# A change to a kernel

A Trainium2 kernel in raw Bass. Each change is traced through the code before it is run; then its result is given, and at the end why.

## The inputs

From the reference program:

~~~python
kernel_name = 'mk_xattn_ffn_d1_seqx_r4_db1f3e'
~~~

The reference program's inputs, by name, type and shape:

~~~text
x: float32 [32, 112, 512]
ctx_2048: float32 [32, 375, 512]
L0_xattn_q_w: float32 [512, 512]
L0_xattn_q_b: float32 [512]
L0_xattn_k_w: float32 [512, 512]
L0_xattn_k_b: float32 [512]
L0_xattn_v_w: float32 [512, 512]
L0_xattn_v_b: float32 [512]
L0_xattn_k_img_w: float32 [512, 512]
L0_xattn_k_img_b: float32 [512]
L0_xattn_v_img_w: float32 [512, 512]
L0_xattn_v_img_b: float32 [512]
L0_xattn_o_w: float32 [512, 512]
L0_xattn_o_b: float32 [512]
L0_xattn_norm_q_w: float32 [512]
L0_xattn_norm_k_w: float32 [512]
L0_xattn_norm_k_img_w: float32 [512]
L0_ffn_w_router: float32 [512]
L0_ffn_wq: float32 [512, 2048]
L0_ffn_bq: float32 [2048]
L0_ffn_wk: float32 [512, 1024]
L0_ffn_bk: float32 [1024]
L0_ffn_wv: float32 [512, 1024]
L0_ffn_bv: float32 [1024]
L0_ffn_wo: float32 [2048, 512]
L0_ffn_w_gate: float32 [512, 2048]
L0_ffn_w_up: float32 [512, 2048]
L0_ffn_w_down: float32 [2048, 512]
L0_ffn_ln1_w: float32 [512]
L0_ffn_ln2_w: float32 [512]
~~~

## The kernel

This version passes the check below. Parts that the changes do not touch are left out, as marked.

~~~python
from contextlib import ExitStack
import concourse.bass as bass
from concourse import mybir
ACT = mybir.ActivationFunctionType
ALU = mybir.AluOpType
AX = mybir.AxisListType
F32 = mybir.dt.float32
F32R = mybir.dt.float32r
BF16 = mybir.dt.bfloat16
B, L, D = 32, 112, 512
IMG, CTX = 257, 375
TXT = CTX - IMG
NH, HD = 16, 32
P = 128
KC = D // P
# ... lines 16 to 21 left out
CTXC = TXT + IMG_MAIN
TOK_ROWS = (L, TXT, P, P)
KEY_AT = (None, 0, TAIL + 1, TAIL + 1 + P)
LN_EPS, RMS_EPS = 1e-5, 1e-6
SCALE = HD ** -0.5
CTX_PARTS = (slice(0, TXT), slice(TXT, CTXC))
CHUNKS = [(0, CHUNK_C), (CHUNK_C, P), (CHUNK_C + P, P)]
TOPK = max(1, int(L * 0.125))
S = B * TOPK
NC = S // L
BPC = B // NC
FH, FKV, FD = 16, 8, 128
FF = 2048
FC = FF // P
FSCALE = FD ** -0.5
HALF = FD // 2
# ... lines 38 to 40 left out
def build(nc, t, out):
    with ExitStack() as ctx:
        def sb(name, shape, dt=F32):
            return ctx.enter_context(nc.sbuf_tensor(name, shape, dt))
        def sem(name):
            return ctx.enter_context(nc.semaphore(name))
        ps = ctx.enter_context(nc.psum_tensor("ps", [P, 8, 512], F32))
        bank0, bank1 = ps[:, 0, :], ps[:, 1, :]
        vtail_dram = nc.dram_tensor("vtail_dram", (B, D), F32, kind="Internal").ap()
        xh_dram = nc.dram_tensor("xh_dram", (B * L, 2 * D), F32, kind="Internal").ap()
        score_dram = nc.dram_tensor("score_dram", (B, L), F32, kind="Internal").ap()
        ident = sb("ident", [P, P])
        ln_eps = sb("ln_eps", [P, 1])
        rms_eps = sb("rms_eps", [P, 1])
        neg_half = sb("neg_half", [P, 1])
        wr = sb("wr", [L, D])
        rank = sb("rank", [L, B])
        later = sb("later", [L, L], BF16)
        slot_far = sb("slot_far", [L, TOPK])
        token_no = sb("token_no", [L, 1])
        token_base = sb("token_base", [L, NC])
        phase1 = ExitStack()
        def p1(name, shape, dt=F32):
            return phase1.enter_context(nc.sbuf_tensor(name, shape, dt))
        W = ["k", "q", "k_img", "v_img", "v", "o"]
        w_hi, w_lo = {}, {}
        for w in W:
            w_hi[w] = p1(f"w_{w}_hi", [P, KC, D], F32R)
            w_lo[w] = p1(f"w_{w}_lo", [P, KC, D], F32R)
# ... lines 70 to 73 left out
        q_bias, k_bias, ki_bias = (p1(n, [P, D]) for n in ("q_bias", "k_bias", "ki_bias"))
        w_txt = p1("w_txt", [P, D])
        w_img = p1("w_img", [P, D])
        out_bias = p1("out_bias", [L, D])
# ... lines 78 to 83 left out
        x_in = p1("x_in", [L, D])
# ... lines 85 to 92 left out
        proj = p1("proj", [P, 4, D + 1])
        nq_row = proj[:, 3, 0:D]
        sq_junk = p1("sq_junk", [P, D + 1], BF16)
# ... lines 96 to 101 left out
        v_txt = p1("v_txt", [CHUNK_C, D])
        v_last = p1("v_last", [CHUNK_C, D])
        v_a = p1("v_a", [P, D])
        v_b = p1("v_b", [P, D])
# ... lines 106 to 115 left out
        stage = prob_flat[:, 0:4 * D].rearrange("p (a n) -> p a n", a=2)
        vbias_cols = prob_flat[:, 4 * D:4 * D + KC * L].rearrange("p (c l) -> p c l", c=KC)
        ctx_tail = prob_flat[:, 4 * D + KC * L:4 * D + KC * (L + B)].rearrange("p (c b) -> p c b", c=KC)
# ... lines 119 to 121 left out
        o_space = p1("o_space", [P, D])
# ... lines 123 to 126 left out
        xh = p1("xh", [L, 2, D])
# ... lines 128 to 132 left out
        out_sb = p1("out_sb", [L, D])
# ... lines 134 to 139 left out
        ring_lo = [sb(f"ring_lo{j}", [P, 4 * FF], F32R) for j in range(3)]
        def parts(rings):
            whole = [r[:].rearrange("p (c n) -> p c n", c=KC) for r in rings]
            half = [rings[1][:, 2 * FF * e:2 * FF * (e + 1)].rearrange("p (c n) -> p c n", c=KC) for e in range(2)]
            return whole[0], half[0], half[1], whole[0], whole[1], rings[2][:].rearrange("p (c n) -> p c n", c=FC)
# ... lines 145 to 148 left out
        fvec = sb("fvec", [P, FH + FKV + 2 * KC])
        bv_row = sb("bv_row", [L, FKV * FD])
        tok = sb("tok", [L, NC], mybir.dt.int32)
        xh_sel = sb("xh_sel", [L, NC, 2, D])
        sel_score = sb("sel_score", [L, NC])
        gate_e = sb("gate_e", [L, NC])
        gate = sb("gate", [L, NC])
        keep = xh_sel[:, :, 0, :]
        sums = sb("sums", [L, NC])
        rstd = sb("rstd", [L, NC])
        under_hT = ExitStack()
        over_hT = under_hT.enter_context(nc.sbuf_tensor("over_hT", [P, KC, S], F32))
        under_hT.close()
        hT_hi = sb("hT_hi", [P, KC, S], F32R)
        over_normed = ExitStack()
        hT_lo = over_normed.enter_context(nc.sbuf_tensor("hT_lo", [P, KC, S], F32R))
        over_normed.close()
        normed = sb("normed", [L, NC, D])
        cos = sb("cos", [P, S])
        sin = sb("sin", [P, S])
        topk = ExitStack()
        def tk(name, shape, dt=F32):
            return topk.enter_context(nc.sbuf_tensor(name, shape, dt))
        chosen = tk("chosen", [L, B], BF16)
        before = tk("before", [L, B])
# ... lines 174 to 178 left out
        qT = qk.enter_context(nc.sbuf_tensor("qT", [P, FH, S], F32))
        kT = qk.enter_context(nc.sbuf_tensor("kT", [P, FKV, S], F32))
        qk.close()
        attnT = qT
        mlp = ExitStack()
        m_prod = mlp.enter_context(nc.sbuf_tensor("m_prod", [P, 2, S], F32))
        m_hi = mlp.enter_context(nc.sbuf_tensor("m_hi", [P, 2, S], F32R))
        m_lo = mlp.enter_context(nc.sbuf_tensor("m_lo", [P, 2, S], F32R))
        down_hi = mlp.enter_context(nc.sbuf_tensor("down_hi", [P, 3, D], F32R))
        mlp.enter_context(nc.sbuf_tensor("mlp_gap", [P, FH * S - 6 * S - 3 * D], F32))
        gate_up_hi = mlp.enter_context(nc.sbuf_tensor("gate_up_hi", [P, 3, 2, KC, P], F32R))
        mlp.close()
        sb("qk_space", [P, (FH + FKV) * S])
        over_vals = ExitStack()
        head_hi = over_vals.enter_context(nc.sbuf_tensor("head_hi", [P, 4, KC, FD], F32R))
        over_vals.close()
# ... lines 195 to 209 stand in the diff
        piece_hi, piece_lo = sem("piece_hi"), sem("piece_lo")
        vecs_ready = sem("vecs_ready")
        pro_full, pro_done, vtail_stored = sem("pro_full"), sem("pro_done"), sem("vtail_stored")
        ctx_loaded, ctx_hi_done, ctx_lo_done = sem("ctx_loaded"), sem("ctx_hi_done"), sem("ctx_lo_done")
        x_loaded, ln1_step, ln1_fixed = sem("x_loaded"), sem("ln1_step"), sem("ln1_fixed")
        xn_ready, xT_hi_done = sem("xn_ready"), sem("xT_hi_done")
        b0_full, b0_done, b1_full, b1_done = sem("b0_full"), sem("b0_done"), sem("b1_full"), sem("b1_done")
        xT_full, xT_lo_done = sem("xT_full"), sem("xT_lo_done")
        sq_done, rms_inv, q_scaled = sem("sq_done"), sem("rms_inv"), sem("q_scaled")
        scaled, turned, k_hi_done, kq_done = sem("scaled"), sem("turned"), sem("k_hi_done"), sem("kq_done")
        tail_step, tail_scaled, tail_turned = sem("tail_step"), sem("tail_scaled"), sem("tail_turned")
        tail_hi_done, tail_ready = sem("tail_hi_done"), sem("tail_ready")
# ... lines 222 to 226 left out
        st_full, exp_done = sem("st_full"), sem("exp_done")
        pv_full, norm_step, pv_done = sem("pv_full"), sem("norm_step"), sem("pv_done")
        oT_hi_done, oT_lo_done, xres_loaded, xres_ready = sem("oT_hi_done"), sem("oT_lo_done"), sem("xres_loaded"), sem("xres_ready")
        ln2_step, ln2_fixed, h_ready = sem("ln2_step"), sem("ln2_fixed"), sem("h_ready")
        rows_ready, passed = sem("rows_ready"), sem("passed")
        score_ready, out_ready = sem("score_ready"), sem("out_ready")
        xh_stored, out_stored, score_stored = sem("xh_stored"), sem("out_stored"), sem("score_stored")
        topk_loaded, score_row_loaded, fvec_loaded = sem("topk_loaded"), sem("score_row_loaded"), sem("fvec_loaded")
        rope_loaded = sem("rope_loaded")
        ring_loaded = [sem(f"ring_loaded{j}") for j in range(3)]
        rank_step, rank_done, chosen_ready, before_full, hot_ready = sem("rank_step"), sem("rank_done"), sem("chosen_ready"), sem("before_full"), sem("hot_ready")
        tok_full, tok_ready, rope_full, rope_ready = sem("tok_full"), sem("tok_ready"), sem("rope_full"), sem("rope_ready")
# ... lines 239 to 245 stand in the diff
        attn_full, attn_ready = sem("attn_full"), sem("attn_ready")
        mid_full, mid_ready = sem("mid_full"), sem("mid_ready")
        mlp_full, silu_exp, silu_step, hid_ready = sem("mlp_full"), sem("silu_exp"), sem("silu_step"), sem("hid_ready")
        down_full, sum_ready, final_ready, scattered = sem("down_full"), sem("sum_ready"), sem("final_ready"), sem("scattered")
        gate_step, gate_exp, consts2 = sem("gate_step"), sem("gate_exp"), sem("consts2")
        hT_hi_done, w_hi_done, w_lo_done = sem("hT_hi_done"), sem("w_hi_done"), sem("w_lo_done")
        gate_up_hi_done, gate_up_lo_done = sem("gate_up_hi_done"), sem("gate_up_lo_done")
        down_hi_done, down_lo_done, down_step = sem("down_hi_done"), sem("down_lo_done"), sem("down_step")
        m_hi_done, m_lo_done = sem("m_hi_done"), sem("m_lo_done")
        block = ctx.enter_context(nc.Block())
        def slot1(n, k):
# ... lines 257 to 270 left out
        def head_weights(h):
            if h < FH + FKV:
                w, lo, cols = (wq, wq_lo, slice(h * FD, (h + 1) * FD)) if h < FH else (wk, wk_lo, slice((h - FH) * FD, (h - FH + 1) * FD))
                return w[:, :, cols], lo[:, :, cols], head_hi[:, h % 4]
            cols = slice(512 * (h - FH - FKV), 512 * (h - FH - FKV + 1))
            return wv[:, :, cols], wv_lo[:, :, cols], wv_hi[:, :, cols]
        @block.sync
        def _(sp):
# ... lines 279 to 298 left out
            def pre():
# ... lines 300 to 303 left out
                def load_rows(names, loaded):
                    for dst, name in names:
                        sp.dma_start(dst, t[name].partition_broadcast(dst.shape[0])).then_inc(loaded, 16)
# ... lines 307 to 320 left out
                load_rows(((out_bias[:], "o_b"), (wr[:], "w_router")), out_rows_loaded)
                for dst, name in ((slot_far, "slot_far"), (token_no, "token_no"), (token_base, "token_base")):
                    sp.dma_start(dst[:], t[name]).then_inc(topk_loaded, 16)
# ... lines 324 to 353 left out
            for dst, name in ((cos_tab, "cos_tab"), (sin_tab, "sin_tab")):
                sp.dma_start(dst[:], t[name]).then_inc(rope_loaded, 16)
            sp.dma_start(fvec[:], t["fvec"]).then_inc(fvec_loaded, 16)
            sp.dma_start(bv_row[:], t["bv"].partition_broadcast(L)).then_inc(fvec_loaded, 16)
# ... lines 358 to 366 left out
        def _(pool):
            def split_ctx(n):
                for part, cols in enumerate(CTX_PARTS):
                    pool.wait_ge(ctx_hi_done, 2 * n + part + 1)
                    nc.gpsimd.tensor_tensor(ctx_lo[:, :, cols], ctx_raw[:, :, cols], ctx_hi[:, :, cols].bitcast(F32), ALU.subtract).then_inc(ctx_lo_done, 1)
            def normalise_x(m):
                pool.wait_ge(ln1_step, 2 * m + 2)
                nc.gpsimd.tensor_tensor(ln1_var[:], ln1_mv[:, 1:2], ln_eps[0:L], ALU.add).then_inc(ln1_fixed, 1)
# ... lines 375 to 378 left out
                nc.gpsimd.tensor_scalar(ln1_shift[:], ln1_mv[:, 0:1], ln1_rstd[:], -1.0, ALU.mult, ALU.mult).then_inc(ln1_fixed, 1)
                pool.wait_ge(ln1_fixed, 3 * m + 3)
                pool.sem_inc(passed, 1)
                nc.gpsimd.tensor_scalar(xn[:], x_in[:], ln1_rstd[:], ln1_shift[:], ALU.mult, ALU.add).then_inc(xn_ready, 1)
            def normalise_h(p):
                pool.wait_ge(ln2_step, 2 * p + 2)
                nc.gpsimd.tensor_tensor(ln2_var[:], ln2_mv[:, 1:2], ln_eps[0:L], ALU.add).then_inc(ln2_fixed, 1)
# ... lines 386 to 389 left out
                nc.gpsimd.tensor_scalar(ln2_shift[:], ln2_mv[:, 0:1], ln2_rstd[:], -1.0, ALU.mult, ALU.mult).then_inc(ln2_fixed, 1)
                pool.wait_ge(ln2_fixed, 3 * p + 3)
                pool.sem_inc(passed, 1)
                nc.gpsimd.tensor_scalar(xh[:, 1], xh[:, 0], ln2_rstd[:], ln2_shift[:], ALU.mult, ALU.add).then_inc(h_ready, 1)
# ... lines 394 to 396 left out
            def output(p):
                pool.wait_ge(score_ready, p + 1)
                nc.gpsimd.tensor_tensor(out_sb[:], xh[:, 0], xh[:, 1], ALU.add).then_inc(out_ready, 1)
            def residual(i):
                pool.wait_ge(xres_loaded, 16 * i + 16)
                nc.gpsimd.tensor_tensor(xh[:, 0], xh[:, 0], out_bias[:], ALU.add).then_inc(xres_ready, 1)
            def pre():
# ... lines 404 to 415 left out
                nc.gpsimd.memset(proj[:, :, D:D + 1], (RMS_EPS * D) ** 0.5)
# ... lines 417 to 433 left out
                nc.gpsimd.tensor_tensor(rstd1[0:B, 4:5], sq_sum[0:B, 4:5], rms_eps[0:B], ALU.add).then_inc(tail_step, 1)
# ... lines 435 to 456 left out
                    inverse_rms(n, 3)
            over_batches(pool, pre, body)
            normalise_h(B - 1)
            output(B - 1)
            def weights_lo(h):
                pool.wait_ge(w_hi_done, h + 1)
                w, lo, hi = head_weights(h)
                nc.gpsimd.tensor_tensor(lo, w, hi.bitcast(F32), ALU.subtract).then_inc(w_lo_done, 1)
            for h in range(4):
                weights_lo(h)
            pool.wait_ge(tok_ready, 1)
# ... lines 468 to 474 stand in the diff
            nc.gpsimd.affine_select(out=causal[:], in_=causal[:], compare_op=ALU.is_ge, fill=MASKED, base=0,
# ... lines 476 to 483 stand in the diff
                    cols = slice(j * P, (j + 1) * P)
                    last = nc.gpsimd.tensor_tensor(lo[:, :, cols], w[:, :, cols], gate_up_hi[:, j % 3, e].bitcast(F32), ALU.subtract)
                last.then_inc(gate_up_lo_done, 1)
            gate_up_rest(0)
            gate_up_rest(1)
            for j in range(FC):
                if j + 2 < FC:
                    gate_up_rest(j + 2)
                pool.wait_ge(down_hi_done, j + 1)
                nc.gpsimd.tensor_tensor(w_down_lo[:, j, :], w_down[:, j, :], down_hi[:, j % 3].bitcast(F32), ALU.subtract).then_inc(down_lo_done, 1)
            for c in range(NC):
                pool.wait_ge(final_ready, c + 1)
                nc.gpsimd.indirect_dma_start(out.rearrange("b l d -> (b l) d"), bass.IndirectOffsetOnAxis(ap=tok[:, c:c + 1], axis=0),
                                             keep[:, c], None).then_inc(scattered, 16)
            pool.wait_ge(scattered, 16 * NC)
        @block.scalar
        def _(act):
            def split_ctx(n, part):
                cols = CTX_PARTS[part]
                if part == 0:
                    act.wait_ge(ctx_loaded, 16 * n + 16)
                nc.scalar.activation(ctx_hi[:, :, cols], ctx_raw[:, :, cols], ACT.Copy).then_inc(ctx_hi_done, 1)
            def x_hi(n):
                act.wait_ge(xT_full, n + 1)
                nc.scalar.activation(xT_hi[:], ps[:, 6, 0:KC * L].rearrange("p (c l) -> p c l", c=KC), ACT.Copy).then_inc(xT_hi_done, 1)
            def squares(n, k):
# ... lines 510 to 514 left out
                nc.scalar.activation(sq_junk[0:rows], proj[0:rows, k, :], ACT.Square, scale=D ** -0.5,
                                     accum_out=sq_sum[0:rows, k:k + 1]).then_inc(sq_done, 1)
            def scale_q(n):
                act.wait_ge(rms_inv, 4 * n + 1)
                nc.scalar.activation(proj[0:L, 0, 0:D], proj[0:L, 0, 0:D], ACT.Copy, scale=rstd1[0:L, 0:1]).then_inc(q_scaled, 1)
            def split_kq(n):
                act.wait_ge(turned, 4 * n + 1)
                q_turned = ps[:, 2, 0:NG * L].rearrange("p (g l) -> p g l", g=NG)
                nc.scalar.activation(q_hi[:], q_turned, ACT.Copy)
                nc.scalar.activation(q_all[:], q_turned, ACT.Copy)
                for k in range(1, 4):
                    rows = TOK_ROWS[k]
                    cols = slice(KEY_AT[k], KEY_AT[k] + rows)
                    k_turned = ps[:, 2 + k, 0:KC * rows].rearrange("p (c l) -> p c l", c=KC)
                    act.wait_ge(turned, 4 * n + k + 1)
                    nc.scalar.activation(k_hi[:, :, cols], k_turned, ACT.Copy)
                    last = nc.scalar.activation(k_all[:, :, cols], k_turned, ACT.Copy)
                last.then_inc(kq_done, 1)
            def turn_top(i, e):
                act.wait_ge(top_full, 2 * i + e + 1)
                nc.scalar.activation(topT[e][:], ps[:, 7, e * L:(e + 1) * L], ACT.Copy).then_inc(topT_ready, 1)
            def exps(i, g):
# ... lines 537 to 539 left out
                nc.scalar.activation(prob[0:CHUNK_C, g % 2, 0, :].rearrange("p (j q) -> p j q", j=GH),
                                     ps[0:CHUNK_C, 2:6, 0:L], ACT.Exp).then_inc(exp_done, 1)
                nc.scalar.activation(prob[:, g % 2, 1:3, :].rearrange("p c (j q) -> p j c q", j=GH),
                                     ps[:, 2:6, L:3 * L].rearrange("p j (c q) -> p j c q", c=2), ACT.Exp).then_inc(exp_done, 1)
            def value_image(n, k):
                full, done, slot, bank, dst = ((b0_full, b0_done, 4 * n + 2, bank0, v_a), (b1_full, b1_done, slot1(n, 2), bank1, v_b))[k]
# ... lines 546 to 548 left out
                nc.scalar.activation(dst[:], bank, ACT.Copy).then_inc(done, 1)
            def value_text(i):
                act.wait_ge(b0_full, 4 * i + 4)
                nc.scalar.activation(v_txt[0:TXT], bank0[0:TXT], ACT.Copy).then_inc(b0_done, 1)
            def o_hi(i):
                act.wait_ge(pv_done, 4 * i + 4)
                nc.scalar.activation(oT_hi[:], oT, ACT.Copy).then_inc(oT_hi_done, 1)
            def pre():
# ... lines 557 to 559 left out
                def piece(j):
                    act.wait_ge(piece_loaded[j % 2], 16 * (j // 2) + 16)
                    nc.scalar.activation(w_hi[W[j // 2]][:, 2 * (j % 2):2 * (j % 2) + 2, :],
                                         stage[:, j % 2, :].rearrange("p (c o) -> p c o", c=2), ACT.Copy).then_inc(piece_hi, 1)
# ... lines 564 to 569 left out
                nc.scalar.activation(k_tail_hi[:], ctx_tail, ACT.Copy).then_inc(tail_split, 1)
# ... lines 571 to 581 left out
                nc.scalar.activation(sq_junk[0:B, 0:D], tail_proj, ACT.Square, scale=D ** -0.5, accum_out=sq_sum[0:B, 4:5]).then_inc(tail_step, 1)
# ... lines 583 to 585 left out
                nc.scalar.activation(xT_hi[:], vbias_cols, ACT.Copy).then_inc(bias_split, 1)
# ... lines 587 to 589 left out
                nc.scalar.activation(k_tail_hi[:], ps[:, 7, 0:KC * B].rearrange("p (c b) -> p c b", c=KC), ACT.Copy).then_inc(tail_hi_done, 1)
# ... lines 591 to 622 left out
            def token_roots(k):
                act.wait_ge(sums_ready, k + 1)
                nc.scalar.activation(rstd[:], sums[:], ACT.Sqrt, bias=rms_eps[0:L], scale=1.0 / D).then_inc(root_ready, 1)
            def hT_scaled(k, at):
                act.wait_ge(fvec_loaded, 32)
                for kc in range(KC):
                    act.wait_ge(hT_full, KC * k + kc + 1)
                    nc.scalar.activation(hT_hi[:, kc, :], ps[:, 4 + kc, 0:S], ACT.Copy, scale=fvec[:, at + kc:at + kc + 1]).then_inc(hT_hi_done, 1)
            def weights_hi(h):
                act.wait_ge(ring_loaded[0 if h < FH else 1], 16 if h < FH else 32)
                if 4 <= h < FH + FKV:
                    act.wait_ge(head_full, h - 3)
                if h >= FH + FKV:
                    act.wait_ge(head_full, FH)
                w, _, hi = head_weights(h)
# ... lines 638 to 657 stand in the diff
                h = k // NC
                if c == 0 and h >= 2:
                    act.wait_ge(attn_full, h - 1)
                nc.scalar.activation(probT[h % 2][:, 0:c + 1, c * L:(c + 1) * L],
                                     ps[0:L, 4 + k % 2, 0:(c + 1) * L].rearrange("t (b q) -> t b q", b=c + 1), ACT.Copy).then_inc(pT_ready, 1)
            for k in range(FH * NC + LAG):
                if k < FH * NC:
                    c = k % NC
                    n_keys = (c + 1) * L
                    act.wait_ge(top_ready, k + 1)
                    if k > LAG:
                        act.wait_ge(pT_full, k - LAG)
                    nc.scalar.activation(prob2[:, k % (LAG + 1), 0:n_keys], ps[0:L, c, 0:n_keys], ACT.Exp, bias=neg_top[:, c:c + 1],
                                         accum_out=prob_sum[:, c:c + 1]).then_inc(prob_ready, 1)
                if k >= LAG:
                    turn_evac(k - LAG)
            def gate_up_rounded(j):
                if j >= 3:
                    act.wait_ge(mlp_full, j - 2)
                for e, w in enumerate((w_gate, w_up)):
                    last = nc.scalar.activation(gate_up_hi[:, j % 3, e], w[:, :, j * P:(j + 1) * P], ACT.Copy)
                last.then_inc(gate_up_hi_done, 1)
            def hidden_rounded(j):
                act.wait_ge(hid_ready, j + 1)
# ... lines 682 to 687 stand in the diff
            gate_up_rounded(0)
            gate_up_rounded(1)
            token_roots(1)
            hT_scaled(1, FH + FKV + KC)
            for j in range(FC):
                if j + 2 < FC:
                    gate_up_rounded(j + 2)
                act.wait_ge(mlp_full, j + 1)
                if j >= 2:
                    act.wait_ge(hid_ready, j - 1)
                nc.scalar.activation(silu_e[:, j % 2, :], ps[:, 2 * (j % 2), 0:S], ACT.Exp, scale=-1.0).then_inc(silu_exp, 1)
                if j:
# ... lines 700 to 704 left out
                nc.scalar.activation(down_hi[:, j % 3], w_down[:, j, :], ACT.Copy).then_inc(down_hi_done, 1)
            hidden_rounded(FC - 1)
        @block.vector
        def _(dve):
# ... lines 709 to 718 left out
            def add_bias(n, k):
                rows, bias = TOK_ROWS[k], (q_bias, k_bias, ki_bias, ki_bias)[k]
                full, done, bank, slot = proj_slot(n, k)
                dve.wait_ge(full, slot + 1)
                nc.vector.tensor_tensor(proj[0:rows, k, 0:D], bank[0:rows], bias[0:rows], ALU.add).then_inc(done, 1)
            def scale_k(n, k):
                rows = TOK_ROWS[k]
                dve.wait_ge(rms_inv, 4 * n + k + 1)
                nc.vector.scalar_tensor_tensor(proj[0:rows, k, 0:D], proj[0:rows, k, 0:D], rstd1[0:rows, k:k + 1],
                                               (w_txt if k == 1 else w_img)[0:rows], ALU.mult, ALU.mult).then_inc(scaled, 1)
# ... lines 729 to 739 left out
            def normalise(i, g):
                dve.wait_ge(pv_full, 4 * i + g + 1)
                bank = ps[:, 6 + g % 2, 0:4 * L].rearrange("p (k q) -> p k q", k=4)
                nc.vector.reciprocal(rec[:], bank[:, 2:4]).then_inc(norm_step, 1)
                dve.wait_ge(norm_step, 8 * i + 2 * g + 1)
                nc.vector.tensor_tensor(o_two[:], bank[:, 0:2], rec[:], ALU.mult).then_inc(norm_step, 1)
# ... lines 746 to 748 left out
                nc.vector.tensor_tensor(oT[:, g], o_two[:, 0], o_two[:, 1], ALU.add).then_inc(pv_done, 1)
# ... lines 750 to 752 left out
            def add_residual(p):
                dve.wait_ge(b1_full, o_slot(p) + 1)
                dve.wait_ge(xres_ready, p + 1)
                nc.vector.tensor_tensor(xh[:, 0], bank1[0:L], xh[:, 0], ALU.add).then_inc(b1_done, 1)
# ... lines 757 to 762 left out
            def ranks(q):
                dve.wait_ge(score_row_loaded, 16 * q + 16)
                nc.vector.scalar_tensor_tensor(equal, score_row[:], score_now[:], later[:], ALU.is_equal, ALU.mult).then_inc(rank_step, 1)
                dve.wait_ge(rank_step, q + 1)
                nc.vector.scalar_tensor_tensor(equal, score_row[:], score_now[:], equal, ALU.is_ge, ALU.subtract,
                                               accum_out=rank[:, bass.ds(q, 1)]).then_inc(rank_done, 1)
            def score(p):
                dve.wait_ge(h_ready, p + 1)
                dve.wait_ge(out_stored, 16 * p + 16)
                nc.vector.scalar_tensor_tensor(score_junk[:], xh[:, 1], 1.0, wr[:], ALU.mult, ALU.mult,
                                               accum_out=score_now[:]).then_inc(score_ready, 1)
            def pre():
# ... lines 775 to 799 left out
                nc.vector.scalar_tensor_tensor(w_txt[:], nq_row, SCALE, w_txt[:], ALU.mult, ALU.mult)
                nc.vector.scalar_tensor_tensor(w_img[:], nq_row, SCALE, w_img[:], ALU.mult, ALU.mult).then_inc(rows_ready, 1)
# ... lines 802 to 807 left out
                nc.vector.tensor_tensor(tail_proj, ps[0:B, 7, :], ki_bias[0:B], ALU.add).then_inc(pro_done, 1)
# ... lines 809 to 814 left out
                nc.vector.scalar_tensor_tensor(tail_proj, tail_proj, sq_sum[0:B, 4:5], w_img[0:B], ALU.mult, ALU.mult).then_inc(tail_scaled, 1)
# ... lines 816 to 818 left out
                nc.vector.tensor_tensor(vbias_cols, vecs[:, 0, :].unsqueeze(2).to_broadcast([P, KC, L]),
                                        vecs[:, 1, :].unsqueeze(2).to_broadcast([P, KC, L]), ALU.add).then_inc(vecs_ready, 1)
# ... lines 821 to 828 left out
                nc.vector.tensor_tensor(out_bias[:], ps[0:L, 7, :], out_bias[:], ALU.add).then_inc(rows_ready, 1)
# ... lines 830 to 877 left out
            nc.vector.scalar_tensor_tensor(before[:], chosen[:], -FAR, ps[0:L, 0, 0:B], ALU.mult, ALU.add).then_inc(rank_step, 1)
# ... lines 879 to 882 left out
            nc.vector.tensor_tensor(tok[:], ps[0:L, 1, 0:NC], token_base[:], ALU.add).then_inc(tok_ready, 1)
            def normalise_tokens(k, src):
                dve.wait_ge(root_ready, k + 1)
                nc.vector.reciprocal(rstd[:], rstd[:]).then_inc(rstd_ready, 1)
                dve.wait_ge(rstd_ready, k + 1)
                for c in range(NC):
                    nc.vector.tensor_scalar(normed[:, c], src(c), rstd[:, c:c + 1], None, ALU.mult).then_inc(normed_ready, 1)
            for c in range(NC):
                dve.wait_ge(gathered[c], 16)
                last = nc.vector.scalar_tensor_tensor(normed[:, c], xh_sel[:, c, 1], 1.0, xh_sel[:, c, 1], ALU.mult, ALU.mult,
                                                      accum_out=sums[:, c:c + 1])
            last.then_inc(sums_ready, 1)
            dve.wait_ge(sums_ready, 1)
            normalise_tokens(0, lambda c: xh_sel[:, c, 1])
            def hT_rest(k, at):
                dve.wait_ge(hT_full, KC * k + KC)
                dve.wait_ge(fvec_loaded, 32)
                for kc in range(KC):
                    dve.wait_ge(hT_hi_done, KC * k + kc + 1)
# ... lines 902 to 942 stand in the diff
                nc.vector.reciprocal(prob_sum[:, c:c + 1], prob_sum[:, c:c + 1]).then_inc(inv_ready, 1)
                dve.wait_ge(inv_ready, k + 1)
                part = prob2[:, k % (LAG + 1), 0:(c + 1) * L]
                nc.vector.tensor_scalar(part, part, prob_sum[:, c:c + 1], None, ALU.mult).then_inc(prob_scaled, 1)
            for k in range(FH * NC + LAG + 3):
                c = k % NC
                if k < FH * NC:
                    dve.wait_ge(att_full, k + 1)
                    nc.vector.tensor_reduce(neg_top[:, c:c + 1], ps[0:L, c, 0:(c + 1) * L], AX.X, ALU.max, negate=True).then_inc(top_ready, 1)
                if 1 <= k <= FH * NC:
                    scale_probs(k - 1)
                h = (k - LAG - 2) // NC - 1
# ... lines 955 to 960 stand in the diff
            for c in range(NC):
                dve.wait_ge(mid_ready, c + 1)
                last = nc.vector.scalar_tensor_tensor(normed[:, c], x_mid[:, c], 1.0, x_mid[:, c], ALU.mult, ALU.mult,
                                                      accum_out=sums[:, c:c + 1])
            last.then_inc(sums_ready, 1)
            dve.wait_ge(sums_ready, 2)
            normalise_tokens(1, lambda c: x_mid[:, c])
            hT_rest(1, FH + FKV + KC)
            def hidden_rest(j):
                dve.wait_ge(m_hi_done, j + 1)
                if j >= 2:
                    dve.wait_ge(down_step, j - 1)
                nc.vector.tensor_tensor(m_lo[:, j % 2, :], m_prod[:, j % 2, :], m_hi[:, j % 2, :].bitcast(F32), ALU.subtract).then_inc(m_lo_done, 1)
            for j in range(FC):
                e = silu_e[:, j % 2, :]
                g, u = (ps[:, 2 * (j % 2) + a, 0:S] for a in range(2))
                dve.wait_ge(silu_exp, j + 1)
                nc.vector.tensor_scalar(e, e, 1.0, None, ALU.add).then_inc(silu_step, 1)
                dve.wait_ge(silu_step, 3 * j + 1)
                nc.vector.reciprocal(e, e).then_inc(silu_step, 1)
                dve.wait_ge(silu_step, 3 * j + 2)
                nc.vector.tensor_tensor(silu_g[:, j % 2, :], g, e, ALU.mult).then_inc(silu_step, 1)
                dve.wait_ge(silu_step, 3 * j + 3)
                nc.vector.tensor_tensor(m_prod[:, j % 2, :], u, silu_g[:, j % 2, :], ALU.mult).then_inc(hid_ready, 1)
# ... lines 985 to 987 left out
            dve.wait_ge(gate_step, NC + 4)
            for c in range(NC):
                dve.wait_ge(down_full, c + 1)
                nc.vector.tensor_tensor(x_mid[:, c], ps[0:L, 4 + c, :], x_mid[:, c], ALU.add).then_inc(sum_ready, 1)
                dve.wait_ge(sum_ready, c + 1)
                nc.vector.scalar_tensor_tensor(keep[:, c], x_mid[:, c], gate[:, c:c + 1], keep[:, c], ALU.mult, ALU.add).then_inc(final_ready, 1)
        @block.tensor
        def _(pe):
            def mm3(o_, a_hi, a_lo, b_hi, b_lo, start, stop):
                nc.tensor.matmul(o_, a_hi, b_hi, start=start, stop=False)
                nc.tensor.matmul(o_, a_hi, b_lo, start=False, stop=False)
                return nc.tensor.matmul(o_, a_lo, b_hi, start=False, stop=stop)
            def project(o_, a_hi, a_lo, cols, w, chunks=range(KC)):
                for kc in chunks:
                    last = mm3(o_, a_hi[:, kc, cols], a_lo[:, kc, cols], w_hi[w][:, kc, :], w_lo[w][:, kc, :], kc == 0, kc == KC - 1)
# ... lines 1003 to 1016 left out
            def keys(n, k):
                cols, w, rows = ((slice(0, TXT), "k", TXT), (slice(TXT, TXT + P), "k_img", P), (slice(TXT + P, CTXC), "k_img", P))[k]
# ... lines 1019 to 1022 left out
                project(bank[0:rows], ctx_hi, ctx_lo, cols, w).then_inc(full, 1)
# ... lines 1024 to 1032 left out
            def values(n, k):
                cols, w, rows = ((slice(TXT, TXT + P), "v_img", P), (slice(TXT + P, CTXC), "v_img", P), (slice(0, TXT), "v", TXT))[k]
                full, done, slot, bank = ((b0_full, b0_done, 4 * n + 2, bank0), (b1_full, b1_done, slot1(n, 2), bank1), (b0_full, b0_done, 4 * n + 3, bank0))[k]
                pe.wait_ge(done, slot)
                project(bank[0:rows], ctx_hi, ctx_lo, cols, w).then_inc(full, 1)
# ... lines 1038 to 1041 left out
            def scores(i, g):
# ... lines 1043 to 1047 left out
                for j in range(GH):
                    head = slice(HD * j, HD * (j + 1))
                    last = nc.tensor.matmul(ps[0:L, 2 + j, 0:NKEY], q_hi[head, g, :], k_hi[head, g, :], start=True, stop=True)
# ... lines 1051 to 1056 left out
            def scores_T(i, g):
# ... lines 1058 to 1063 left out
                for c, (at, rows) in enumerate(CHUNKS):
                    cols = slice(at, at + rows)
                    out_cols = slice(c * L, (c + 1) * L)
                    pick = pick_c if c == 0 else pick_img
                    for j in range(GH):
                        head = slice(HD * j, HD * (j + 1))
                        nc.tensor.matmul(ps[0:rows, 2 + j, out_cols], k_all[head, g, cols], q_all[head, g, :], start=True, stop=False)
                    for j in range(GH):
                        head = slice(HD * j, HD * (j + 1))
                        last = nc.tensor.matmul(ps[0:rows, 2 + j, out_cols], pick[head, g, :], topT[g // 2][head, :], start=False, stop=True)
                last.then_inc(st_full, 1)
            def weighted_values(i, g, n):
# ... lines 1076 to 1087 left out
                for slot, terms in enumerate(sources):
                    for e, (left, c, rows) in enumerate(terms):
                        for j in range(GH):
                            h = GH * g + j
                            cols = slice(HD * h, HD * (h + 1)) if slot < 2 else slice(0, HD)
                            last = nc.tensor.matmul(ps[HD * j:HD * (j + 1), bank, slot * L:(slot + 1) * L], left[0:rows, cols],
# ... lines 1094 to 1174 left out
            last.then_inc(tok_full, 1)
            pe.wait_ge(rope_loaded, 32)
            for k, table in enumerate((cos_tab, sin_tab)):
                nc.tensor.matmul(ps[:, 2 + k, 0:S], table[:], hot, start=True, stop=True).then_inc(rope_full, 1)
            def turn_tokens(k):
                pe.wait_ge(normed_ready, NC * k + NC)
                for kc in range(KC):
                    for c in range(NC):
                        last = nc.tensor.transpose(ps[:, 4 + kc, c * L:(c + 1) * L], normed[:, c, kc * P:(kc + 1) * P], ident[0:L, 0:L])
                    last.then_inc(hT_full, 1)
            turn_tokens(0)
            pe.wait_ge(hT_ready, KC)
# ... lines 1187 to 1193 stand in the diff
                last.then_inc(head_full, 1)
            for k in range(2 * NC):
                half, c = k // NC, k % NC
                pe.wait_ge(w_lo_done, FH + FKV + half + 1)
                if k >= 2:
                    pe.wait_ge(val_ready, k - 1)
                _, lo, hi = head_weights(FH + FKV + half)
                cols = slice(c * L, (c + 1) * L)
                for kc in range(KC):
                    last = mm3(ps[0:L, 2 + k % 2, :], hT_hi[:, kc, cols], hT_lo[:, kc, cols], hi[:, kc, :], lo[:, kc, :], kc == 0, kc == KC - 1)
                last.then_inc(val_full, 1)
            def att(k):
                h, c = k // NC, k % NC
                if c == 0:
                    pe.wait_ge(head_ready, FH + h // 2 + 1)
                if k >= NC:
                    pe.wait_ge(prob_ready, k - NC + 1)
                o_ = ps[0:L, c, 0:(c + 1) * L]
                nc.tensor.matmul(o_, qT[:, h, c * L:(c + 1) * L], kT[:, h // 2, 0:(c + 1) * L], start=True, stop=False)
                nc.tensor.matmul(o_[:, c * L:(c + 1) * L], ident_bf[:], causal[:], start=False, stop=True).then_inc(att_full, 1)
            def turn_probs(k):
                c = k % NC
                pe.wait_ge(prob_scaled, k + 1)
                if k >= 2:
                    pe.wait_ge(pT_ready, k - 1)
                for b in range(c + 1):
                    last = nc.tensor.transpose(ps[0:L, 4 + k % 2, b * L:(b + 1) * L], prob2[:, k % (LAG + 1), b * L:(b + 1) * L], ident[0:L, 0:L])
# ... lines 1221 to 1226 stand in the diff
                    last = nc.tensor.matmul(ps[:, 6 + h % 2, b * L:S], vals[:, b, (h // 2) * FD:(h // 2 + 1) * FD], probT[h % 2][:, b, b * L:S],
# ... lines 1228 to 1234 stand in the diff
                if LAG <= k < FH * NC + LAG:
                    turn_probs(k - LAG)
                if k > NC + LAG and (k - LAG) % NC == 1:
                    weigh((k - LAG) // NC - 1)
            pe.wait_ge(ring_loaded[2], 16)
            pe.wait_ge(attn_ready, FH)
            for c in range(NC):
                for h in range(FH):
                    last = nc.tensor.matmul(ps[0:L, c, :], attnT[:, h, c * L:(c + 1) * L], wo[:, h, :], start=h == 0, stop=h == FH - 1)
                last.then_inc(mid_full, 1)
            turn_tokens(1)
            pe.wait_ge(hT_ready, 2 * KC)
            pe.wait_ge(mid_ready, NC)
            def down(j):
                pe.wait_ge(m_lo_done, j + 1)
                pe.wait_ge(down_lo_done, j + 1)
                for c in range(NC):
                    cols = slice(c * L, (c + 1) * L)
                    last = mm3(ps[0:L, 4 + c, :], m_hi[:, j % 2, cols], m_lo[:, j % 2, cols], down_hi[:, j % 3], w_down_lo[:, j, :],
# ... lines 1254 to 1258 left out
            for j in range(FC + 2):
                if j < FC:
# ... lines 1261 to 1263 left out
                    for e, lo in enumerate((w_gate_lo, w_up_lo)):
                        for kc in range(KC):
                            last = mm3(ps[:, 2 * (j % 2) + e, 0:S], gate_up_hi[:, j % 3, e, kc, :], lo[:, kc, j * P:(j + 1) * P],
                                       hT_hi[:, kc, :], hT_lo[:, kc, :], kc == 0, kc == KC - 1)
# ... lines 1268 to 1270 left out
def kernel(**inputs):
# ... lines 1272 to 1292 left out
    arrays["fvec"] = c(np.concatenate([a[f_ + "bq"].reshape(FH, FD).T, a[f_ + "bk"].reshape(FKV, FD).T,
# ... lines 1294 to 1304 left out
    arrays["cos_tab"] = np.concatenate([np.cos(angle), np.cos(angle)], 1).astype(f)
    arrays["sin_tab"] = np.concatenate([np.sin(angle), -np.sin(angle)], 1).astype(f)
# ... lines 1307 to 1312 left out
    out = nc.dram_tensor("out_dram", (B, L, D), F32, kind="ExternalOutput").ap()
# ... lines 1314 to 1316 left out
~~~

## The check

Each version is built for the chip and then run in the instruction-level simulator with its race detector on. The run must end, and the outputs must be finite and agree with the reference within bounds. A version can fail by a data race, a semaphore race, a deadlock, NaN or inf, wrong values, a read of memory that it has not written, or a refusal by the build. The simulator fills memory that was never written with NaN and refuses most reads of bytes that still belong to an earlier tile.

## Change 1, to the kernel above

~~~diff
--- before.py
+++ after.py
@@ -195,15 +195,15 @@
         vals = sb("vals", [L, NC, FKV * FD])
         x_mid = vals[:, :, 0:D]
         rows4 = sb("rows4", [P, LAG + 1, S])
-        biased, rot = rows4[:, 0:2], rows4[:, 2:4]
         causal = sb("causal", [L, L], BF16)
         ident_bf = sb("ident_bf", [L, L], BF16)
         neg_top = sb("neg_top", [L, NC])
         prob_sum = sb("prob_sum", [L, NC])
+        cos_k = sb("cos_k", [P, S])
+        sin_k = sb("sin_k", [P, S])
         prob2 = rows4[0:L]
         probT = [x[0:L].rearrange("l c d -> l (c d)")[:, 0:NC * S].rearrange("l (c s) -> l c s", c=NC) for x in (normed, over_hT)]
-        silu_e = biased
-        silu_g = rot
+        silu_e, silu_g = rows4[:, 0:2], rows4[:, 2:4]
         consts_zeroed, consts_ready = sem("consts_zeroed"), sem("consts_ready")
         vecs_loaded, rows_loaded, tails_loaded = sem("vecs_loaded"), sem("rows_loaded"), sem("tails_loaded")
         piece_loaded = [sem("piece_loaded0"), sem("piece_loaded1")]
@@ -239,7 +239,7 @@
         gathered = [sem(f"gathered{c}") for c in range(NC)]
         sums_ready, root_ready, rstd_ready, normed_ready = sem("sums_ready"), sem("root_ready"), sem("rstd_ready"), sem("normed_ready")
         hT_full, hT_ready = sem("hT_full"), sem("hT_ready")
-        head_full, head_biased, rot_step, head_ready = sem("head_full"), sem("head_biased"), sem("rot_step"), sem("head_ready")
+        head_full, head_read, head_ready = sem("head_full"), sem("head_read"), sem("head_ready")
         val_full, val_ready = sem("val_full"), sem("val_ready")
         att_full, top_ready, prob_ready = sem("att_full"), sem("top_ready"), sem("prob_ready")
         inv_ready, prob_scaled, pT_full, pT_ready = sem("inv_ready"), sem("prob_scaled"), sem("pT_full"), sem("pT_ready")
@@ -468,7 +468,7 @@
             for c in range(NC):
                 nc.gpsimd.indirect_dma_start(xh_sel[:, c].rearrange("l a d -> l (a d)"), None, xh_dram,
                                              bass.IndirectOffsetOnAxis(ap=tok[:, c:c + 1], axis=0)).then_inc(gathered[c], 16)
-            pool.wait_ge(rope_ready, 2)
+            pool.wait_ge(rope_ready, 4)
             nc.gpsimd.memset(causal[:], 0.0)
             nc.gpsimd.memset(ident_bf[:], 0.0).then_inc(consts2, 1)
             pool.wait_ge(consts2, 1)
@@ -476,8 +476,14 @@
                                     pattern=[[-1, L]], channel_multiplier=1)
             nc.gpsimd.affine_select(out=ident_bf[:], in_=ident_bf[:], compare_op=ALU.not_equal, fill=1.0, base=0,
                                     pattern=[[-1, L]], channel_multiplier=1).then_inc(consts2, 1)
-            for h in range(4, FH + FKV + 2):
-                weights_lo(h)
+            def rotate(h):
+                pool.wait_ge(head_read, h + 1)
+                dst = qT[:, h, :] if h < FH else kT[:, h - FH, :]
+                nc.gpsimd.tensor_tensor(dst, dst, rows4[:, h % 4], ALU.add).then_inc(head_ready, 1)
+            for h in range(FH + FKV):
+                if h + 4 < FH + FKV + 2:
+                    weights_lo(h + 4)
+                rotate(h)
             def gate_up_rest(j):
                 pool.wait_ge(gate_up_hi_done, j + 1)
                 for e, (w, lo) in enumerate(((w_gate, w_gate_lo), (w_up, w_up_lo))):
@@ -638,20 +644,16 @@
                 nc.scalar.activation(hi, w, ACT.Copy).then_inc(w_hi_done, 1)
             for h in range(4):
                 weights_hi(h)
+            act.wait_ge(rope_full, 2)
             for k, table in enumerate((cos, sin)):
-                act.wait_ge(rope_full, k + 1)
                 nc.scalar.activation(table[:], ps[:, 2 + k, 0:S], ACT.Copy).then_inc(rope_ready, 1)
+            for k, table in enumerate((cos_k, sin_k)):
+                nc.scalar.activation(table[:], ps[:, 2 + k, 0:S], ACT.Copy, scale=FSCALE).then_inc(rope_ready, 1)
             token_roots(0)
             hT_scaled(0, FH + FKV)
-            for h in range(FH + FKV):
-                act.wait_ge(head_full, h + 1)
-                if h >= 2:
-                    act.wait_ge(head_ready, h - 1)
-                nc.scalar.activation(biased[:, h % 2, :], ps[:, h % 2, 0:S], ACT.Identity, bias=fvec[:, h:h + 1]).then_inc(head_biased, 1)
-                if h + 4 < FH + FKV + 2:
-                    weights_hi(h + 4)
-            act.wait_ge(gate_step, NC)
-            nc.scalar.activation(gate_e[:], sel_score[:], ACT.Exp, scale=-1.0).then_inc(gate_exp, 1)
+            for h in range(4, FH + FKV + 2):
+                weights_hi(h)
+            act.wait_ge(head_ready, FH + FKV)
             def turn_evac(k):
                 c = k % NC
                 act.wait_ge(pT_full, k + 1)
@@ -682,6 +684,8 @@
                 if j >= 2:
                     act.wait_ge(down_step, j - 1)
                 nc.scalar.activation(m_hi[:, j % 2, :], m_prod[:, j % 2, :], ACT.Copy).then_inc(m_hi_done, 1)
+            act.wait_ge(gate_step, NC)
+            nc.scalar.activation(gate_e[:], sel_score[:], ACT.Exp, scale=-1.0).then_inc(gate_exp, 1)
             act.wait_ge(attn_full, FH)
             act.wait_ge(ring_loaded[0], 32)
             act.wait_ge(ring_loaded[1], 48)
@@ -902,41 +906,23 @@
                     nc.vector.scalar_tensor_tensor(hT_lo[:, kc, :], ps[:, 4 + kc, 0:S], fvec[:, at + kc:at + kc + 1],
                                                    hT_hi[:, kc, :].bitcast(F32), ALU.mult, ALU.subtract).then_inc(hT_ready, 1)
             hT_rest(0, FH + FKV)
-            dve.wait_ge(rope_ready, 2)
+            dve.wait_ge(rope_ready, 4)
             for h in range(FH + FKV):
-                dve.wait_ge(head_biased, h + 1)
-                b = biased[:, h % 2, :]
+                dve.wait_ge(head_full, h + 1)
+                if h >= 4:
+                    dve.wait_ge(head_ready, h - 3)
+                head, bias = ps[:, h % 2, 0:S], fvec[:, h:h + 1]
                 dst = qT[:, h, :] if h < FH else kT[:, h - FH, :]
-                if h >= 2:
-                    dve.wait_ge(head_ready, h - 1)
-                r = rot[:, h % 2, :]
-                scale = 1.0 if h < FH else FSCALE
-                nc.vector.scalar_tensor_tensor(r[0:HALF], b[HALF:P], scale, sin[HALF:P], ALU.mult, ALU.mult)
-                nc.vector.scalar_tensor_tensor(r[HALF:P], b[0:HALF], scale, sin[0:HALF], ALU.mult, ALU.mult)
-                nc.vector.scalar_tensor_tensor(dst, b, scale, cos[:], ALU.mult, ALU.mult).then_inc(rot_step, 1)
-                dve.wait_ge(rot_step, h + 1)
-                nc.vector.tensor_tensor(dst, dst, r, ALU.add).then_inc(head_ready, 1)
-            dve.wait_ge(head_ready, FH + FKV)
-            for c in range(NC):
-                if c:
-                    dve.wait_ge(gate_step, c)
-                nc.vector.scalar_tensor_tensor(rows4[0:L].rearrange("l a s -> l (a s)")[:, 0:D], xh_sel[:, c, 1], 1.0, wr[:],
-                                               ALU.mult, ALU.mult, accum_out=sel_score[:, c:c + 1]).then_inc(gate_step, 1)
+                c_, s_ = (cos, sin) if h < FH else (cos_k, sin_k)
+                r = rows4[:, h % 4]
+                nc.vector.scalar_tensor_tensor(r[0:HALF], head[HALF:P], bias[HALF:P], s_[HALF:P], ALU.add, ALU.mult)
+                nc.vector.scalar_tensor_tensor(r[HALF:P], head[0:HALF], bias[0:HALF], s_[0:HALF], ALU.add, ALU.mult)
+                nc.vector.scalar_tensor_tensor(dst, head, bias, c_[:], ALU.add, ALU.mult).then_inc(head_read, 1)
             dve.wait_ge(fvec_loaded, 32)
             for k in range(2 * NC):
                 dve.wait_ge(val_full, k + 1)
                 half = slice(512 * (k // NC), 512 * (k // NC) + 512)
                 nc.vector.tensor_tensor(vals[:, k % NC, half], ps[0:L, 2 + k % 2, :], bv_row[:, half], ALU.add).then_inc(val_ready, 1)
-            dve.wait_ge(gate_exp, 1)
-            nc.vector.tensor_scalar(gate_e[:], gate_e[:], 1.0, None, ALU.add).then_inc(gate_step, 1)
-            dve.wait_ge(gate_step, NC + 1)
-            nc.vector.reciprocal(gate[:], gate_e[:]).then_inc(gate_step, 1)
-            dve.wait_ge(gate_step, NC + 2)
-            nc.vector.tensor_scalar(gate_e[:], gate[:], -1.0, 1.0, ALU.mult, ALU.add).then_inc(gate_step, 1)
-            dve.wait_ge(gate_step, NC + 3)
-            for c in range(NC):
-                last = nc.vector.scalar_tensor_tensor(keep[:, c], xh_sel[:, c, 1], gate_e[:, c:c + 1], xh_sel[:, c, 0], ALU.mult, ALU.add)
-            last.then_inc(gate_step, 1)
             def scale_probs(k):
                 c = k % NC
                 dve.wait_ge(prob_ready, k + 1)
@@ -955,6 +941,21 @@
                 if (k - LAG - 2) % NC == 0 and h >= 0:
                     dve.wait_ge(attn_full, h + 1)
                     nc.vector.tensor_copy(attnT[:, h, :], ps[:, 6 + h % 2, 0:S]).then_inc(attn_ready, 1)
+            for c in range(NC):
+                if c:
+                    dve.wait_ge(gate_step, c)
+                nc.vector.scalar_tensor_tensor(rows4[0:L].rearrange("l a s -> l (a s)")[:, 0:D], xh_sel[:, c, 1], 1.0, wr[:],
+                                               ALU.mult, ALU.mult, accum_out=sel_score[:, c:c + 1]).then_inc(gate_step, 1)
+            dve.wait_ge(gate_exp, 1)
+            nc.vector.tensor_scalar(gate_e[:], gate_e[:], 1.0, None, ALU.add).then_inc(gate_step, 1)
+            dve.wait_ge(gate_step, NC + 1)
+            nc.vector.reciprocal(gate[:], gate_e[:]).then_inc(gate_step, 1)
+            dve.wait_ge(gate_step, NC + 2)
+            nc.vector.tensor_scalar(gate_e[:], gate[:], -1.0, 1.0, ALU.mult, ALU.add).then_inc(gate_step, 1)
+            dve.wait_ge(gate_step, NC + 3)
+            for c in range(NC):
+                last = nc.vector.scalar_tensor_tensor(keep[:, c], xh_sel[:, c, 1], gate_e[:, c:c + 1], xh_sel[:, c, 0], ALU.mult, ALU.add)
+            last.then_inc(gate_step, 1)
             for c in range(NC):
                 dve.wait_ge(mid_full, c + 1)
                 nc.vector.tensor_tensor(x_mid[:, c], ps[0:L, c, :], xh_sel[:, c, 1], ALU.add).then_inc(mid_ready, 1)
@@ -1187,7 +1188,7 @@
             for h in range(FH + FKV):
                 pe.wait_ge(w_lo_done, h + 1)
                 if h >= 2:
-                    pe.wait_ge(head_biased, h - 1)
+                    pe.wait_ge(head_read, h - 1)
                 _, lo, hi = head_weights(h)
                 for kc in range(KC):
                     last = mm3(ps[:, h % 2, 0:S], hi[:, kc, :], lo[:, kc, :], hT_hi[:, kc, :], hT_lo[:, kc, :], kc == 0, kc == KC - 1)
@@ -1221,6 +1222,8 @@
                 last.then_inc(pT_full, 1)
             def weigh(h):
                 pe.wait_ge(pT_ready, NC * h + NC)
+                if h == 0:
+                    pe.wait_ge(val_ready, 2 * NC)
                 if h >= 2:
                     pe.wait_ge(attn_ready, h - 1)
                 for b in range(NC):
@@ -1228,7 +1231,6 @@
                                             start=b == 0, stop=b == NC - 1)
                 last.then_inc(attn_full, 1)
             pe.wait_ge(consts2, 2)
-            pe.wait_ge(val_ready, 2 * NC)
             for k in range(FH * NC + LAG + 2):
                 if k < FH * NC:
                     att(k)
~~~

### Trace

1. The diff, hunk by hunk:
 - Allocation: `biased` and `rot` go. `cos_k` and `sin_k` [P, S] are added. `silu_e, silu_g` are still `rows4[:, 0:2]` and `rows4[:, 2:4]`.
 - Semaphores: `head_biased` and `rot_step` go; `head_read` is new.
 - Pool: `rope_ready` target 2 → 4; new `rotate(h)` adds `rows4[:, h % 4]` into qT/kT and now increments `head_ready`.
 - ACT: a joint wait on `rope_full` 2; four table copies from banks 2 and 3; the bias loop goes; a wait on `head_ready` 24 before attention; the gate exp moves after attention.
 - DVE: rotary products read banks 0/1 directly; the gate block moves after attention.
 - PE: heads wait on `head_read`; `val_ready, 2 * NC` moves from before the `att` loop into `weigh(0)`.

2. Constants: L = 112, TOPK = 14, S = 32·14 = 448, NC = 448/112 = 4, BPC = 8, FH = 16, FKV = 8, 24 heads. Since rows4 is indexed `h % 4` and sliced `2:4`, and the old code used the same slices, LAG + 1 is at least 4; LAG itself is on a left-out line. The tables add 2·448·4 = 3584 bytes per partition; the total cannot be formed, and the growth is small.

3. Are the new DVE operands legal? `scalar_tensor_tensor(r[0:HALF], head[HALF:P], bias[HALF:P], s_[HALF:P], ALU.add, ALU.mult)` has one PSUM tensor input, and its SBUF inputs (pointer scalar and `s_`) both start at partition 64. The Trainium skill's Vector page concerns SBUF inputs starting in different quadrants; here they agree, in all three products. Pool's `tensor_tensor(dst, dst, rows4[:, h % 4], ALU.add)` touches only SBUF. The bias bytes are covered by `dve.wait_ge(fvec_loaded, 32)` in `hT_rest(0, ...)`. Legal.

4. Is the arithmetic kept? Old: (x + bias)·scale·cos plus the swapped half times sin. New: (x + bias)·cos with `cos_k` = FSCALE·cos for h ≥ 16. `Copy` with `scale=FSCALE` supplies that. Values agree up to rounding.

5. Tables: ACT waits `rope_full` 2, then reads banks 2, 3, 2, 3, reaching `rope_ready` 4; DVE waits 4. Could PE overwrite bank 2 first? The first value matmul needs `w_lo_done` 25, which needs `weights_hi(24)`, issued after the copies on ACT's FIFO. `cos_k` is written only after both rope matmuls, so a reuse of the table bytes by it would also follow their reads.

6. Head pipeline slots. h = 0 to 3: DVE fills rows4 0 to 3 with no `head_ready` wait. h = 4: slot 0, `head_ready` 1, meaning rotate(0) is done. h = 12: slot 0, wait 9, rotate(8) done. h = 23: slot 3, wait 20, rotate(19) done. Pool's `head_read, h + 1` comes from the last of three DVE products. PE's head 2 into bank 0 waits `head_read` 1, so DVE has read head 0. Slots and banks hold.

7. Can the three-way loop lock? Pool at h = 0 runs `weights_lo(4)`, needing ACT `weights_hi(4)`, needing `head_full` 1, needing only `w_lo_done` 1 from the first four. At h = 20, `weights_lo(24)` needs `head_full` 16 and `w_hi_done` 25. Head 16 needs `w_lo_done` 17, made at rotate step 12, and `head_read` 15; DVE head 14 needs `head_ready` 11. Everything named lies earlier, so no cycle. `head_hi` slot reuse waits `head_full, h - 3`, and PE waited for `w_lo_done` before that head, so Pool's read is over too.

8. rows4 as prob2: ACT waits `head_ready` 24 before the first exp, so Pool has finished with every slot. After attention DVE writes `sel_score` junk over the first 512 elements of rows4. Its last attention trip waits `attn_full` 16 (k = FH·NC + LAG + 2 gives h = 15), and PE's transposes precede that. The first `silu_e` write follows `mlp_full` 1, which follows `mid_ready` 4, which follows the gate block. Closed.

9. Gate block: ACT reaches `gate_step, NC` after its attention loop, DVE makes counts 1 to 4 after its own and then waits `gate_exp`. ACT's loop needs nothing from the gate. `keep` writes `xh_sel[:, c, 0]`, while the mid add reads `xh_sel[:, c, 1]`. Closed.

10. PE's moved wait. The question: does `val_ready` 8 protect only `vals`, or also the PSUM banks? The value loop writes `ps[0:L, 2 + k % 2, :]`: k = 6 in bank 2, k = 7 in bank 3. Its waits are `val_ready, k - 1`: at k = 7 the count is 6, so DVE has read values 0 to 5 only. DVE reads these banks with `tensor_tensor(vals[...], ps[0:L, 2 + k % 2, :], bv_row[...], ALU.add)` after `val_full` 7 and 8.

11. PE's next writes: `o_ = ps[0:L, c, 0:(c + 1) * L]`. att(0) uses bank 0, att(1) bank 1, att(2) bank 2, columns 0:336, att(3) bank 3, columns 0:448. Their waits: at c = 0 `head_ready` 17, already reached since value work needed `w_lo_done` 25, behind rotate(19) in Pool's queue; `prob_ready` only from k = 4. `consts2` 2 was met before the heads. `weigh`, with the new `val_ready` wait, first runs at k = NC + LAG + 1, at least 8.

12. Does another edge order DVE's reads of values 6 and 7 before att(2) and att(3)? With LAG at least 3, `turn_probs(0)` comes at k = 3 or later, and after `att(3)` in that trip, so its `prob_scaled` wait is too late. att(4) would be ordered by `prob_ready` 1, since ACT's exp follows `top_ready` 1, which DVE issues after its value adds; but banks 2 and 3 were already rewritten. Nothing closes this. att(0) and att(1) are different: heads 22 and 23 in banks 0/1 were read by DVE before `val_ready` 1, which PE did wait for.

13. Timing of the overlap: after `val_full` 8 DVE must still add value 7 from bank 3, a 512-column fp32 PSUM operand. Meanwhile PE runs six short matmuls, at most 336 columns wide, before att(3) writes bank 3, same partitions 0:112. The Trainium skill's PSUM page says a TensorE write and a VectorE access of one bank and quadrant at once is a collision the hardware does not arbitrate, so overlap is a hazard as well as an overwrite. Even where timing spares it, no semaphore orders the pair.

14. `vals` itself is covered: `weigh(0)` waits `val_ready` 8 before reading. The move kept the data dependence and lost the bank dependence.

15. Weighing: the rotary rewrite, tables, rows4 reuse and gate move close. The one open place is att(2)/att(3) writing banks 2 and 3 against DVE's reads of values 6 and 7, absent from every wait chain. The race detector should report it before any wrong value is compared. The forecast is a data race on PSUM.

Verdict before the run: it fails with a data race (chance of passing: 4 in 100).

### Result

The version failed with a data race.

~~~text
PsumBankConflict: PSUM bank conflict (core 0): DVE READ(ps) and the earlier PE WRITE(ps) both use PSUM bank 2, partitions 0-31, and nothing orders them: the earlier instruction is PE instruction #11908 and engine DVE is only synchronized with PE instructions through #11891.
Prior Instruction I-5690 :  PE Matmult out=[dt.float32@ps_set+1024:[[4096, 112], [1, 336]]] in=[dt.float32@kT_set:[[3584, 128], [1, 336]], dt.float32@qT_set+224:[[7168, 128], [1, 112]]] start_tensor_calc=True stop_tensor_calc=False tile_size=(128, 128) tile_position=(0, 0) 
Current Instruction I-2420 : DVE TensorTensor wait:S[val_full]>=7 out=[dt.float32@vals_set+2560:[[4096, 112], [1, 512]]] in=[dt.float32@ps_set+1024:[[4096, 112], [1, 512]], dt.float32@bv_row_set+512:[[1024, 112], [1, 512]]] op=AluOpType.add  update:S[val_ready]++1
~~~

## Trying a fix

Steps 10 to 12 found this: PE I-5690 is att(2), `ps+1024`, 336 columns in bank 2. DVE I-2420, behind `val_full` 7, is value 6's read. Both late reads need ordering: `val_ready` 7 before att(2), 8 before att(3). Waiting inside `att` preserves the early start.

~~~diff
--- before.py
+++ after.py
@@ -1210,4 +1210,6 @@
                 if k >= NC:
                     pe.wait_ge(prob_ready, k - NC + 1)
+                elif k >= 2:
+                    pe.wait_ge(val_ready, NC + k + 1)
                 o_ = ps[0:L, c, 0:(c + 1) * L]
                 nc.tensor.matmul(o_, qT[:, h, c * L:(c + 1) * L], kT[:, h // 2, 0:(c + 1) * L], start=True, stop=False)
~~~

At k = 2 and 3 the targets are 7 and 8, exactly the adds that release banks 2 and 3. DVE needs only `val_full` 7 and 8 for them, both issued before attention, so no cycle forms. Increment 8 follows the counted seven on DVE. No space is added. The remaining risk is a second fault hidden behind this one, likely in the moved gate block or the reused allocations on left-out lines; the printed waits there hold. Chance of passing: 90 in 100.

The patched version passed the check.

The pass confirms that `val_ready` 7 and 8 order value 6's read before att(2) and value 7's before att(3), without a deadlock; the patched version was not run on a chip. It cures the fault. att(2) now waits for value 6's add but may still run beside value 7's, and att(3) waits for both; att(0) and att(1) keep their early start. PE passes count 8 before `weigh(0)`, so the wait there is now redundant. The old single wait before the loop would also do.

## Why change 1 failed

The Trainium skill's PSUM page and the check share the deciding rule: two engines that touch one bank and quadrant must be ordered, because the chip does not arbitrate and an overlap would raise an error or corrupt the read. Whether timing gives the overlap was not run. Before the change, `pe.wait_ge(val_ready, 2 * NC)` ahead of the `att` loop guarded the two banks as well as `vals`.

The trace in hindsight. The forecast was right. Steps 10 to 12 decided it.

Step 11 has one false clause: "`consts2` 2 was met before the heads". In their loop PE heads 0 to 3 wait only for `w_lo_done` 1 to 4 from Pool, which issues them before its `consts2` work, so they may run earlier. It precedes the value matmuls, through `w_lo_done` 25. The finding is unaffected.

The bound LAG ≥ 3 in steps 2 and 12 is inferred, its definition being left out; step 5's words on table bytes rest on unprinted placement. The patched version keeps the rotary pipeline and the gate move, so the check accepts what steps 3 to 9 closed. The trace named no second fault, and the run showed none.

To carry over. When a wait on a consumer's semaphore is moved later because its SBUF result is needed later, check also which buffers that consumer reads, PSUM banks included, and whether the producer rewrites them in between. Count the last loop trips, where a wait such as `val_ready, k - 1` leaves the final two reads uncovered.
